# A change to a kernel

A Trainium2 kernel in Tile. Each change is traced through the code before it is run; then its result is given, and at the end why.

## The inputs

From the reference program:

~~~python
kernel_name = 'mk_conv_seq_d4_conv_nchw512_3b5af4'
~~~

The reference program's inputs, by name, type and shape:

~~~text
x: float32 [8, 512, 32, 32]
L0_conv_Wf: float32 [64, 512]
L0_conv_bf: float32 [64]
L0_conv_gamma_f: float32 [64]
L0_conv_beta_f: float32 [64]
L0_conv_Wg: float32 [64, 512]
L0_conv_bg: float32 [64]
L0_conv_gamma_g: float32 [64]
L0_conv_beta_g: float32 [64]
L0_conv_Wh: float32 [64, 512]
L0_conv_bh: float32 [64]
L0_conv_Wv: float32 [512, 64]
L0_conv_bv: float32 [512]
L1_conv_gamma: float32 [512]
L1_conv_beta: float32 [512]
L1_conv_wq: float32 [512, 512]
L1_conv_bq: float32 [512]
L1_conv_wk: float32 [512, 512]
L1_conv_bk: float32 [512]
L1_conv_wv: float32 [512, 512]
L1_conv_bv: float32 [512]
L1_conv_wp: float32 [512, 512]
L1_conv_bp: float32 [512]
L2_conv_W_w: float32 [384, 512]
L2_conv_W_b: float32 [384]
L2_conv_Z_w: float32 [512, 128]
L2_conv_bn_gamma: float32 [512]
L2_conv_bn_beta: float32 [512]
L2_conv_bn_mean: float32 [512]
L2_conv_bn_var: float32 [512]
L3_conv_rsign_bias: float32 [512]
L3_conv_W: float32 [512, 512]
L3_conv_bn_gamma: float32 [512]
L3_conv_bn_beta: float32 [512]
L3_conv_bn_mean: float32 [512]
L3_conv_bn_var: float32 [512]
L3_conv_pr_slope: float32 [512]
L3_conv_pr_shift: float32 [512]
L3_conv_pr_bias: float32 [512]
~~~

## The kernel

This version passes the check below. Parts that the changes do not touch are left out, as marked.

~~~python
from contextlib import ExitStack
import concourse.bass as bass
import concourse.tile as tile
from concourse import mybir
from concourse._compat import with_exitstack
from concourse.masks import make_identity
F32 = mybir.dt.float32
BF16 = mybir.dt.bfloat16
I32 = mybir.dt.int32
AF = mybir.ActivationFunctionType
ALU = mybir.AluOpType
AX = mybir.AxisListType
PSUM = bass.MemoryType.PSUM
P = 128
B = 8
C = 512
N = 1024
CC = C // P
NT = N // P
HF = 512
NH = N // HF
NTH = HF // P
MID = 64
NPAIR = B // 2
EPS = 1e-5
GROUP = 16
VEC512 = [
# ... lines 28 to 36 left out
    "L2_conv_bn_var",
    "L3_conv_rsign_bias",
    "L3_conv_bn_gamma",
    "L3_conv_bn_beta",
    "L3_conv_bn_mean",
    "L3_conv_bn_var",
    "L3_conv_pr_slope",
    "L3_conv_pr_shift",
    "L3_conv_pr_bias",
]
VEC64 = [
    "L0_conv_bf",
    "L0_conv_bg",
    "L0_conv_gamma_f",
    "L0_conv_gamma_g",
    "L0_conv_beta_f",
    "L0_conv_beta_g",
]
COL = {n: 4 * i for i, n in enumerate(VEC512)}
COL.update({n: 4 * len(VEC512) + i for i, n in enumerate(VEC64)})
COL["L2_conv_W_b"] = 4 * len(VEC512) + len(VEC64)
NCOL = COL["L2_conv_W_b"] + 2
NSTEP = 11
GUARD = 1e20
RATIO = 8.0
EBUFS = 8
@with_exitstack
def kernel_body(
    ctx: ExitStack,
    tc: tile.TileContext,
    x: bass.AP,
    w_fg: bass.AP,
    w_h: bass.AP,
    w_v0: bass.AP,
    w_q: bass.AP,
    w_k: bass.AP,
    w_v: bass.AP,
    w_p: bass.AP,
# ... lines 75 to 80 left out
):
    nc = tc.nc
    mm = nc.tensor.matmul
    const = ctx.enter_context(tc.tile_pool(name="const", bufs=1))
    wpool = ctx.enter_context(tc.tile_pool(name="weights", bufs=1))
    keep = ctx.enter_context(tc.tile_pool(name="keep", bufs=1))
    xpool = ctx.enter_context(tc.tile_pool(name="x", bufs=2))
    stat = ctx.enter_context(tc.tile_pool(name="stat", bufs=2))
    spin = ctx.enter_context(tc.tile_pool(name="spin", bufs=2))
    fpool = ctx.enter_context(tc.tile_pool(name="f", bufs=2))
    dram = ctx.enter_context(tc.tile_pool(name="dram", bufs=1, space=bass.MemoryType.DRAM))
    psum = {}
    def wide():
        return psum["wide"].tile([P, N], F32, tag="wide", name="wide")
    def quad():
        return psum["bank"].tile([P, 4, P], F32, tag="bank", name="quad")
    def bank():
        return psum["bank"].tile([P, HF], F32, tag="bank", name="bank")
    def psum_pools(stack, wides, banks):
        psum.clear()
        for name, n in (("wide", wides), ("bank", banks)):
            if n:
                psum[name] = stack.enter_context(
                    tc.tile_pool(name=f"{name}{n}", bufs=n, space=PSUM, reuse_waits="tile")
                )
    def load_x(b):
        t = xpool.tile([P, CC, N], F32, tag="x", name="xt")
        src = x[b].rearrange("(cc p) n -> p cc n", p=P)
        for cc in range(CC):
            nc.sync.dma_start(out=t[:, cc, :], in_=src[:, cc, :])
        return t
    def half(i):
        return bass.ts(i, HF)
    def side(i):
        return slice(i * MID, (i + 1) * MID)
    sbw = {}
    def load_w(name, src, shape, pool=wpool, eng=nc.sync, tag=None):
        t = pool.tile(shape, F32, tag=tag or name, name=name)
        eng.dma_start(out=t, in_=src)
        sbw[name] = t
        return t
    early = ctx.enter_context(ExitStack())
    psum_pools(early, 2, 4)
    a1 = early.enter_context(tc.tile_pool(name="a1", bufs=1))
    load_w("fg", w_fg, [P, CC, P], a1, nc.scalar)
    first = load_x(0)
    load_w("h", w_h, [P, CC, MID], a1, nc.scalar)
    ident = const.tile([P, P], F32, tag="ident", name="ident")
    make_identity(nc, ident)
    def block_ones(size, value, name):
        n = P // size
        member = const.tile([P, n], F32, tag=name + "_m", name=name + "_m")
        nc.vector.tensor_reduce(
            member, ident.rearrange("p (g j) -> p g j", j=size), AX.X, ALU.add
        )
        t = const.tile([P, n, size], F32, tag=name, name=name)
        nc.vector.tensor_scalar(
            t, member.unsqueeze(2).to_broadcast([P, n, size]), value, None, ALU.mult
        )
        return t.rearrange("p g j -> p (g j)")
    mask2 = block_ones(MID, 1.0, "mask2")
    gmat = block_ones(GROUP, 1.0 / GROUP, "gmat")
    fold = a1.tile([P, 2, MID], F32, tag="fold", name="fold")
    for i in range(2):
        nc.vector.tensor_tensor(fold[:, i, :], ident[:, 0:MID], ident[:, MID:P], ALU.add)
    nc.vector.tensor_scalar(fold, fold, 0.5, None, ALU.mult)
    fold = fold.rearrange("p g j -> p (g j)")
    ct = const.tile([P, NCOL], F32, tag="ct", name="ct")
    nc.scalar.dma_start(out=ct, in_=cols)
    bg_row = const.tile([P, P], F32, tag="bg_row", name="bg_row")
    nc.gpsimd.dma_start(out=bg_row, in_=rows[MID + C :].partition_broadcast(P))
    bvc = const.tile([P, CC], F32, tag="bvc", name="bvc")
    nc.gpsimd.dma_start(out=bvc, in_=rows[MID : MID + C].rearrange("(cc p) -> p cc", p=P))
    bhc = const.tile([P, 1], F32, tag="bhc", name="bhc")
    wv2 = const.tile([P, C], F32, tag="wv2", name="wv2")
    for i in range(2):
        both = side(i)
        nc.gpsimd.dma_start(out=bhc[both, :], in_=rows[0:MID].rearrange("(p o) -> p o", o=1))
        nc.gpsimd.dma_start(out=wv2[both, :], in_=w_v0)
    quarters = const.tile([P, NSTEP], F32, tag="quarters", name="quarters")
    for s in range(NSTEP):
        nc.gpsimd.memset(quarters[:, s : s + 1], 0.25**s)
    def vec(name):
        return ct[:, COL[name] : COL[name] + CC]
    def col(name, i):
        return ct[:, COL[name] + i : COL[name] + i + 1]
    def rsqrt_eps(pool, var, n, name):
        v = pool.tile([P, n], F32, tag=name + "_v", name=name + "_v")
        r = pool.tile([P, n], F32, tag=name + "_r", name=name + "_r")
        e = pool.tile([P, n], F32, tag=name + "_e", name=name + "_e")
        nc.vector.tensor_scalar(v, var, EPS, None, ALU.add)
        nc.scalar.activation(e, v, AF.Sqrt)
        nc.vector.reciprocal(r, e)
        nc.vector.tensor_tensor(e, r, r, ALU.mult)
        nc.vector.tensor_tensor(e, e, v, ALU.mult)
        nc.vector.tensor_scalar(e, e, -0.5, 1.5, ALU.mult, ALU.add)
        nc.vector.tensor_tensor(r, r, e, ALU.mult)
        return r
    f_dram = [dram.tile([P, HF], F32, name=f"f_dram{b}") for b in range(B)]
    gm = [keep.tile([P, 3, P], F32, tag=f"gm{j}", name=f"gm{j}") for j in range(NPAIR)]
    sw3 = wpool.tile([P, CC, C], BF16, tag="sw3", name="sw3")
    sa3 = const.tile([P, CC], F32, tag="sa3", name="sa3")
    cb3 = const.tile([P, CC], F32, tag="cb3", name="cb3")
    inv2 = const.tile([P, CC], F32, tag="inv2", name="inv2")
    bb2 = const.tile([P, CC], F32, tag="bb2", name="bb2")
    wu = wpool.tile([P, CC, C], F32, tag="wu", name="wu")
    wo = wpool.tile([P, CC, C], F32, tag="wo", name="wo")
    bu = const.tile([P, CC], F32, tag="bu", name="bu")
    bo = const.tile([P, CC], F32, tag="bo", name="bo")
    bvo = const.tile([P, CC], F32, tag="bvo", name="bvo")
    su = wpool.tile([P, 3, 2, C // 2], F32, tag="su", name="su")
    so = wpool.tile([P, 3, 2, C // 2], F32, tag="so", name="so")
    order = [B - 2, B - 1] + list(range(B - 2))
    resident, pvs = {}, {}
    def evacuate(k, dst, ps, bias):
        if k % 2:
            nc.scalar.activation(dst, ps, AF.Identity, bias=bias)
        else:
            nc.vector.tensor_scalar(dst, ps, bias, None, ALU.add)
    def load_f(b):
        t = fpool.tile([P, HF], F32, tag="f", name="fb")
        nc.sync.dma_start(out=t, in_=f_dram[b])
        return t
    def weights0(b):
        rr = side(b % 2)
        ps = bank()
        mm(out=ps, lhsT=gm[b // 2][rr, 0, :], rhs=wv2[rr, :], start=True, stop=True)
        t = fpool.tile([P, C], F32, tag="pv", name="pv", bufs=2)
        if b % 2:
            nc.vector.tensor_copy(t, ps)
        else:
            nc.scalar.copy(t, ps)
        return t
    def quarters_of(t, rows, cols):
        return [t[:, rows[k], cols[m]] for m in range(2) for k in range(2)]
    def sums_of(a, more):
        a11, a12, a21, a22 = a
        s1, s2, s4 = more
        tt = nc.vector.tensor_tensor
        tt(s1, a21, a22, ALU.add)
        tt(s2, s1, a11, ALU.subtract)
        tt(a21, a11, a21, ALU.subtract)
        tt(s4, a12, s2, ALU.subtract)
        return {"A11": a11, "A12": a12, "A22": a22, "S1": s1, "S2": s2, "S3": a21, "S4": s4}
    def differences_of(b, more):
        b11, b12, b21, b22 = b
        t1, t2, t4 = more
        tt = nc.vector.tensor_tensor
        tt(t1, b12, b11, ALU.subtract)
        tt(t2, b22, t1, ALU.subtract)
        tt(b12, b22, b12, ALU.subtract)
        tt(t4, b21, t2, ALU.subtract)
        return {"B11": b11, "B21": b21, "B22": b22, "T1": t1, "T2": t2, "T3": b12, "T4": t4}
    def seven(term, c11, c12, c21, c22, b1=None, b2=None, exp=None):
        def move(dst, ps, bias):
            if bias is None:
                nc.scalar.copy(dst, ps)
            else:
                nc.scalar.activation(dst, ps, AF.Identity, bias=bias)
        def plus(ps, bias, u, dst):
            if bias is None:
                nc.vector.tensor_tensor(dst, ps, u, ALU.add)
            else:
                nc.vector.scalar_tensor_tensor(dst, ps, bias, u, ALU.add, ALU.add)
# ... lines 245 to 269 left out
    def product_of(lt, rhs, view=None, parts=1):
        def term(ps, ka, kb, first, last):
            fresh = ps is None
            if fresh:
# ... lines 274 to 288 left out
    def enter(xt, f, pv):
        st = stat.tile([P, CC, NH, 6], F32, tag="st1", name="st1")
        mv = stat.tile([P, CC, 2], F32, tag="mv1", name="mv1")
        for oc in range(CC):
# ... lines 293 to 309 left out
        ps = bank()
        mean = stat.tile([P, CC], F32, tag="mean1", name="mean1")
        dev = stat.tile([P, CC], F32, tag="dev1", name="dev1")
        nc.vector.tensor_tensor(mv[:, :, 0], mv[:, :, 0], bo, ALU.subtract)
        mm(out=ps[:, 0:CC], lhsT=gmat, rhs=mv[:, :, 0], start=True, stop=True)
# ... lines 315 to 319 left out
        ps = bank()
        mm(out=ps[:, 0:CC], lhsT=gmat, rhs=dev, start=True, stop=True)
        sc = rsqrt_eps(stat, ps[:, 0:CC], CC, "r1")
        bi = stat.tile([P, CC], F32, tag="bi1", name="bi1")
# ... lines 324 to 330 left out
    def normal(env, xt):
        sc, bi = norm
        ht = env["big"].tile([P, CC, N], F32, tag="h", name="h")
        for cc in range(CC):
            s1, b1 = sc[:, cc : cc + 1], bi[:, cc : cc + 1]
            if cc % 2:
                nc.scalar.activation(ht[:, cc, :], xt[:, cc, :], AF.Identity, bias=b1, scale=s1)
            else:
                nc.vector.tensor_scalar(ht[:, cc, :], xt[:, cc, :], s1, b1, ALU.mult, ALU.add)
        return ht
    chunks = [slice(0, 2), slice(2, 4)]
    def split_h(env, ht):
        hs = env["big"].tile([P, 3, 2, HF], F32, tag="hs", name="hs")
        b = [ht[:, chunks[k], half(n)] for k in range(2) for n in range(2)]
        return differences_of(b, [hs[:, i] for i in range(3)])
    def make_u(env, hb, got):
        ut = env["big"].tile([P, CC, N], F32, tag="uv", name="ut")
# ... lines 348 to 362 left out
        us = env["big"].tile([P, 3, 2, HF], F32, tag="us", name="us")
# ... lines 364 to 381 left out
    def scores1(env, hb, ua, es):
        scale = float(C) ** -0.5
        esum = env["small"].tile([P, N], F32, tag="esum", name="esum", bufs=1)
        for i in range(NTH):
            lo, hi = (env["e"].tile([P, N], F32, tag="e", name="e") for _ in range(2))
# ... lines 387 to 402 left out
    def values1(env, xt, vt, es, r, more):
        tt = nc.vector.tensor_tensor
        small = env["small"]
# ... lines 406 to 413 left out
        )
        def group(ps, a, e, r_, first, last):
            for t in range(NTH):
                mm(
                    out=ps,
                    lhsT=a[:, t, bass.ts(r_, P)],
                    rhs=e[t],
                    start=first and t == 0,
                    stop=last and t == NTH - 1,
                    skip_group_check=True,
                )
        def scaled(dst, oc, h):
            nc.vector.tensor_tensor(dst, dst, r[:, h, :], ALU.mult)
            xs = xt[:, oc, half(h)]
            nc.gpsimd.tensor_tensor(xs, xs, dst, ALU.add)
        def temp(k):
            return small.tile([P, HF], F32, tag=("half_a", "half_b")[k], name="o_" + "ab"[k])
# ... lines 431 to 461 left out
        for i in range(2):
            group(pc[i], a11, e11, i, True, False)
            nc.scalar.copy(p5[i], pc[i])
            yield
        for i in range(2):
            group(pc[i], a12, e22, i, False, True)
            d = temp(i)
            tt(d, pc[i], u[i], ALU.add)
# ... lines 470 to 472 left out
        for i in range(2):
            group(pd[i], a21, e12, i, True, False)
            tt(p5[i], p5[i], u[i], ALU.add)
            tt(p5[i], pd[i], p5[i], ALU.add)
            scaled(p5[i], 2 + i, 1)
            yield
        for i in range(2):
            group(pd[i], a22, e21, i, False, True)
            tt(u[i], pd[i], u[i], ALU.add)
            scaled(u[i], 2 + i, 0)
            yield
    def project2(env, xt, fill=lambda h: None):
        big = env["big"]
        tpg = big.tile([P, 3, N], F32, tag="us", name="tpg")
        tt, pt = tpg[:, 0:1, :], tpg[:, 1:2, :]
        gt = tpg[:, 2, :].rearrange("p (t c) -> p t c", c=P)
        for h in reversed(range(NH)):
            for i, dst in enumerate((tt, pt)):
                ps = bank()
                for cc in range(CC):
                    mm(
                        out=ps,
                        lhsT=sbw["tpg"][:, cc, bass.ts(i, P)],
                        rhs=xt[:, cc, half(h)],
                        start=cc == 0,
                        stop=cc == CC - 1,
                    )
                evacuate(i, dst[:, 0, half(h)], ps, col("L2_conv_W_b", i))
                fill(h)
            ps = bank().rearrange("p (t c) -> p t c", c=P)
            for i in range(4):
                for cc in range(CC):
                    mm(
                        out=ps[:, i, :],
                        lhsT=xt[:, cc, bass.ts(4 * h + i, P)],
                        rhs=sbw["tpg"][:, cc, 2 * P : 3 * P],
                        start=cc == 0,
                        stop=cc == CC - 1,
                    )
            nc.vector.tensor_tensor(
                gt[:, bass.ts(h, 4), :], ps, bg_row.unsqueeze(1).to_broadcast([P, 4, P]), ALU.add
            )
            fill(h)
        return tt, pt, gt
    def close2(env, xt, att, h, r=None):
        for oc in range(CC):
            ps = bank()
            mm(out=ps, lhsT=sbw["z"][:, bass.ts(oc, P)], rhs=att, start=True, stop=True)
            z = env["small"].tile([P, HF], F32, tag="half_b", name="z")
            if r is None:
                nc.scalar.copy(z, ps)
            else:
                nc.vector.tensor_tensor(z, ps, r, ALU.mult)
            nc.scalar.activation(
                z, z, AF.Identity, bias=bb2[:, oc : oc + 1], scale=inv2[:, oc : oc + 1]
            )
            xs = xt[:, oc, half(h)]
            nc.gpsimd.tensor_tensor(xs, xs, z, ALU.add)
    def leave(env, xt, dst, fill=lambda h: None):
        small = env["small"]
        for h in range(NH):
            sg = env["e"].tile([P, CC, HF], BF16, tag="e", name="sg")
            for cc in range(CC):
                nc.scalar.activation(
                    sg[:, cc, :],
                    xt[:, cc, half(h)],
                    AF.Sign,
                    bias=col("L3_conv_rsign_bias", cc),
                )
            for oc in range(CC):
                cb = cb3[:, oc : oc + 1]
                ps = bank()
                for cc in range(CC):
                    mm(
                        out=ps,
                        lhsT=sw3[:, cc, bass.ts(oc, P)],
                        rhs=sg[:, cc, :],
                        start=cc == 0,
                        stop=cc == CC - 1,
                    )
                t = small.tile([P, HF], F32, tag="half_a", name="t3")
                up = small.tile([P, HF], F32, tag="half_b", name="up3")
                nc.vector.scalar_tensor_tensor(
                    t, ps, sa3[:, oc : oc + 1], xt[:, oc, half(h)], ALU.mult, ALU.add
                )
                nc.scalar.activation(up, t, AF.Relu, bias=cb)
                nc.vector.tensor_scalar(t, t, cb, 0.0, ALU.add, ALU.min)
                nc.vector.scalar_tensor_tensor(
                    t, t, col("L3_conv_pr_slope", oc), up, ALU.mult, ALU.add
                )
                nc.scalar.activation(up, t, AF.Identity, bias=col("L3_conv_pr_bias", oc))
                nc.sync.dma_start(out=dst[:, oc, half(h)], in_=up)
                fill(h)
    def channels(ap):
        return ap.rearrange("(cc p) n -> p cc n", p=P)
    def scores2(env, pt, tt, fill):
        es, esum = [], None
        for t in range(NT):
            e = env["e"].tile([P, N], F32, tag="e", name="e")
            for h in range(NH):
                ps = bank()
                mm(
                    out=ps,
                    lhsT=pt[:, 0, bass.ts(t, P)],
                    rhs=tt[:, 0, half(h)],
                    start=True,
                    stop=True,
                )
                nc.scalar.activation(e[:, half(h)], ps, AF.Exp, scale=float(P) ** -0.5)
            if t == 1:
                esum = env["small"].tile([P, N], F32, tag="esum", name="esum", bufs=1)
                nc.vector.tensor_tensor(esum, es[0], e, ALU.add)
            elif t:
                nc.vector.tensor_tensor(esum, esum, e, ALU.add)
            es.append(e)
            fill(t)
        return es, esum
    def inverse_sums(env, esum, row):
        ps = bank()
        for h in range(NH):
            mm(
                out=ps[side(h), :],
                lhsT=ones2[:, 0:MID],
                rhs=esum[:, half(h)],
                start=True,
                stop=True,
            )
        r = env["small"].tile([P, HF], F32, tag="rsum", name="rsum", bufs=1)
        nc.vector.reciprocal(r, ps)
        full = env["small"].tile([P, NH, HF], F32, tag="rfull", name="rfull", bufs=1)
        for h in range(NH):
            for i in range(2):
                nc.sync.dma_start(out=full[side(i), h, :], in_=r[side(h), :])
        for h in range(NH):
            nc.sync.dma_start(
                out=guard[4 * row : 4 * row + 4, h, :],
                in_=r[h * MID : h * MID + 1, :].rearrange("o (a b) -> o a b", b=P),
            )
        return full
    def entering(n):
        b = order[n]
        f = load_f(b)
        def steps():
            while b // 2 not in ready:
                next(behind)
            if b % 2 == 0:
                for i in (b, b + 1):
                    pvs[i] = weights0(i)
            yield from enter(resident[b], f, pvs.pop(b))
        return steps()
    def fast(env, n, hb, ua):
        b = order[n]
        xt = resident.pop(b)
        more = n + 1 < B
        ahead = entering(n + 1) if more else iter(())
        count = [0]
        def chore(every):
            count[0] += 1
            if count[0] % every == 0:
                next(behind, None)
        es = [None] * NT
        for k, _ in enumerate(scores1(env, hb, ua, es)):
            if k >= 7 and k % 3 == 0:
                next(ahead, None)
            chore(2)
# ... lines 638 to 640 left out
        vt = env["big"].tile([P, NT, C], F32, tag="uv", name="vt")
        r = None
        for _ in make_v(hb, vt):
            if r is None:
                r = inverse_sums(env, esum, n)
            chore(2)
        scratch = env["big"].tile([P, 3, N], F32, tag="us", name="scratch")
        got = []
        steps = iter(())
        for k, _ in enumerate(values1(env, xt, vt, es, r, scratch)):
            chore(2)
            if k == 5 and more:
                nxt = resident[order[n + 1]]
                hb = split_h(env, normal(env, nxt))
        if more:
            steps = make_u(env, hb, got)
        def fill(k=1):
            for _ in range(k):
                next(steps, None)
        tt, pt, gt = project2(env, xt, lambda h: fill(1 - h))
        es, esum = scores2(env, pt, tt, lambda t: fill(t % 2))
        atts = []
        for h in range(NH):
            ps = bank()
            for t in range(NT):
                mm(
                    out=ps,
                    lhsT=gt[:, t, :],
                    rhs=es[t][:, half(h)],
                    start=t == 0,
                    stop=t == NT - 1,
                )
            att = env["small"].tile([P, HF], F32, tag="half_a", name="att")
            nc.scalar.copy(att, ps)
            atts.append(att)
            if h == 0:
                r = inverse_sums(env, esum, B + n)
        close2(env, xt, atts[0], 0, r[:, 0, :])
        fill()
        close2(env, xt, atts[1], 1, r[:, 1, :])
        fill(2)
        leave(env, xt, channels(out[b]), lambda h: fill(1 - h))
        for _ in steps:
            pass
        if n + 2 < B and order[n + 2] not in resident:
            resident[order[n + 2]] = load_x(order[n + 2])
        return hb, got[0] if more else None
    def chain(j, split):
        ff, gg, gh = (gm[j][:, i, :] for i in range(3))
        tr = spin.tile([P, NSTEP + 1], F32, tag="tr", name="tr")
        def column(name):
            return spin.tile([P, 1], F32, tag=name, name=name)
        def products(a, at):
            ps = [bank()] if not split else [bank(), bank()]
            pa, pb = ps[0][:, 0:P], ps[-1][:, 0:P] if split else ps[0][:, P : 2 * P]
            mm(out=pa, lhsT=at, rhs=a, start=True, stop=True)
            mm(out=pb, lhsT=a, rhs=at, start=True, stop=True)
            return ps[0], pa, pb
        def evict(got, r=None, again=None, full=None):
            both, pa, pb = got
            cur = spin.tile([P, 2, P], F32, tag="cur", name="cur")
            parts = [(cur[:, 0], pa), (cur[:, 1], pb)]
            if not split:
                parts = [(cur.rearrange("p i c -> p (i c)"), both[:, 0 : 2 * P])]
            for i, (dst, ps) in enumerate(parts):
                if r is None:
                    if i or not split:
                        nc.scalar.copy(dst, ps)
                    else:
                        nc.vector.tensor_copy(dst, ps)
                elif i:
                    nc.scalar.activation(dst, ps, AF.Copy, scale=full)
                elif again is None:
                    nc.vector.tensor_scalar(dst, ps, r, None, ALU.mult)
                else:
                    nc.vector.tensor_scalar(dst, ps, r, again, ALU.mult, ALU.mult)
            return cur
        def diagonal(u, v):
            d = spin.tile([P, P], F32, tag="diag", name="diag", bufs=1)
            t = column("tj")
            nc.vector.tensor_tensor(d, u, v, ALU.mult)
            nc.vector.tensor_reduce(t, d, AX.X, ALU.add)
            return t
        def total(t, s):
            ps = bank()
            mm(out=ps[:, 0:1], lhsT=mask2, rhs=t, start=True, stop=True)
            nc.vector.tensor_copy(tr[:, s : s + 1], ps[:, 0:1])
# ... lines 728 to 742 left out
        for s in range(1, NSTEP + 1):
            cur = evict(products(cur[:, 0], cur[:, 1]))
            yield
            got = products(cur[:, 0], cur[:, 1])
            if t is None:
                cur = evict(got)
            else:
                total(t, s - 1)
                r, r2, r4 = column("r"), column("r2"), column("r4")
# ... lines 752 to 755 left out
                cur = evict(got, r2, r2, r4)
            t = diagonal(cur[:, 0], ident)
            yield
        total(t, NSTEP)
        ln = spin.tile([P, NSTEP], F32, tag="ln", name="ln")
# ... lines 761 to 763 left out
        nc.vector.tensor_reduce(rsig, ln, AX.X, ALU.add)
        nc.scalar.activation(rsig, rsig, AF.Exp, scale=-0.125)
        nc.vector.tensor_tensor(rsig, rsig, root, ALU.mult)
        for i in range(2):
            rr = side(i)
            nc.vector.tensor_scalar(
                ff[rr, :].rearrange("p (i c) -> p i c", c=MID),
                gh[rr, rr].unsqueeze(1).to_broadcast([MID, 2, MID]),
                rsig[rr, :],
                None,
# ... lines 774 to 779 left out
    def chains():
        for j in rest:
            yield from chain(j, False)
    behind = chains()
    env = {}
    a2 = early.enter_context(tc.tile_pool(name="a2", bufs=2))
    fs, gs = ([a1.tile([P, HF], F32, tag=f"{n}{b}", name=f"{n}{b}") for b in range(B)] for n in "fg")
    ht_pair = [a1.tile([P, NT, P], F32, tag=f"ht{j}", name=f"ht{j}") for j in range(NPAIR)]
    st = a1.tile([P, 2, B, 6], F32, tag="st", name="st")
    def turn(b, src, dst, k):
        tp = quad()
        for i in range(4):
            nc.tensor.transpose(tp[:, i, :], src[:, bass.ts(i, P)], ident)
        to = dst.rearrange("p (h t) c -> p h t c", t=4)[:, :, :, side(b % 2)]
        tp = tp.rearrange("p t (h c) -> p h t c", c=MID)
        if k:
            nc.scalar.copy(to, tp)
        else:
            nc.vector.tensor_copy(to, tp)
    def sign_weights():
        w3 = sbw["w3"]
        absw = a1.tile([P, 2, C], F32, tag="absw", name="absw")
        for cc in range(CC):
            nc.scalar.activation(sw3[:, cc, :], w3[:, cc, :], AF.Sign)
            nc.scalar.activation(absw[:, min(cc, 1), :], w3[:, cc, :], AF.Abs)
            if cc:
                nc.vector.tensor_tensor(absw[:, 0, :], absw[:, 0, :], absw[:, 1, :], ALU.add)
        return absw[:, 0, :]
    def scale_signs(total):
        ones = a1.tile([P, 1], F32, tag="ones", name="ones")
        nc.vector.memset(ones, 1.0)
        ps = bank()
        for oc in range(CC):
            mm(
                out=ps[:, oc : oc + 1],
                lhsT=total[:, bass.ts(oc, P)],
                rhs=ones,
                start=True,
                stop=True,
            )
        a = rsqrt_eps(a1, vec("L3_conv_bn_var"), CC, "r3")
        nc.vector.tensor_tensor(a, a, vec("L3_conv_bn_gamma"), ALU.mult)
        nc.vector.tensor_tensor(cb3, a, vec("L3_conv_bn_mean"), ALU.mult)
        nc.vector.tensor_tensor(cb3, vec("L3_conv_bn_beta"), cb3, ALU.subtract)
        nc.vector.tensor_tensor(cb3, cb3, vec("L3_conv_pr_shift"), ALU.subtract)
        nc.vector.scalar_tensor_tensor(sa3, ps[:, 0:CC], 1.0 / C, a, ALU.mult, ALU.mult)
        a = rsqrt_eps(a1, vec("L2_conv_bn_var"), CC, "r2")
        nc.vector.tensor_tensor(inv2, a, vec("L2_conv_bn_gamma"), ALU.mult)
        nc.vector.tensor_tensor(bb2, inv2, vec("L2_conv_bn_mean"), ALU.mult)
        nc.vector.tensor_tensor(bb2, vec("L2_conv_bn_beta"), bb2, ALU.subtract)
    later = {
        1: [("w3", w_3, a1)],
        2: [("q", w_q, a1)],
        3: [("k", w_k, a1)],
        4: [("v", w_v, a1)],
        6: [("z", w_z, wpool), ("tpg", w_tpg, wpool)],
    }
    shapes = {"z": [P, C], "tpg": [P, CC, 3 * P]}
    w0 = [sbw["fg"][:, :, 0:MID], sbw["fg"][:, :, MID:], sbw["h"]]
    last = None
    for b in range(B):
        xt = load_x(b) if b else first
        for name, src, pool in later.get(b, ()):
            load_w(name, src, shapes.get(name, [P, CC, C]), pool)
# ... lines 844 to 846 left out
        def products(i, cc):
            for h in range(NH):
                mm(
                    out=banks[i][side(h), :],
                    lhsT=w0[i][:, cc, :],
                    rhs=xt[:, cc, half(h)],
                    start=cc == 0,
                    stop=cc == CC - 1,
                )
# ... lines 856 to 859 left out
        for i in range(3):
# ... lines 861 to 863 left out
            if i == 0:
                nc.scalar.copy(fs[b], banks[i])
                nc.vector.bn_stats(st[:, 0, b, :], fs[b])
            elif i == 1:
                nc.vector.tensor_copy(gs[b], banks[i])
                nc.vector.bn_stats(st[:, 1, b, :], gs[b])
                if last is not None:
                    turn(last[0], last[1], ht_pair[last[0] // 2], 0)
        hraw = a2.tile([P, HF], F32, tag="hraw", name="hraw")
        nc.scalar.activation(hraw, banks[2], AF.Identity, bias=bhc)
        last = b, hraw
        if b == 3:
            total3 = sign_weights()
# ... lines 877 to 879 left out
    def natural(name, tag):
        t = nat[name] = a1.tile([P, CC, C], F32, tag=tag, name="nat_" + name)
# ... lines 882 to 894 left out
    def product(lt, rhs, dst):
        for i in range(CC // 2):
            ps = wide()
            for k in range(2):
                for oc in range(CC):
                    mm(
                        out=ps[:, half(k)],
                        lhsT=lt[:, oc, bass.ts(2 * i + k, P)],
                        rhs=rhs[:, oc, :],
                        start=oc == 0,
                        stop=oc == CC - 1,
                    )
                    if k == 0 or oc < CC - 1:
                        yield
            to = dst[:, 2 * i : 2 * i + 2, :].rearrange("p o c -> p (o c)")
            if i % 2:
                nc.vector.tensor_copy(to, ps)
            else:
                nc.scalar.copy(to, ps)
            yield
    def biases():
        ps = bank()
        for cc in range(CC):
            for oc in range(CC):
                mm(
                    out=ps[:, cc : cc + 1],
                    lhsT=nat["k"][:, oc, bass.ts(cc, P)],
                    rhs=col("L1_conv_bq", oc),
                    start=oc == 0,
                    stop=oc == CC - 1,
                )
            if cc == 1:
                yield
        nc.vector.tensor_copy(bu, ps[:, 0:CC])
        yield
        ps = bank()
        for oc in range(CC):
            for cc in range(CC):
                mm(
                    out=ps[:, oc : oc + 1],
                    lhsT=sbw["p"][:, cc, bass.ts(oc, P)],
                    rhs=bvc[:, cc : cc + 1],
                    start=cc == 0,
                    stop=cc == CC - 1,
                )
            if oc == 1:
                yield
        nc.vector.tensor_tensor(bo, ps[:, 0:CC], vec("L1_conv_bp"), ALU.add)
        nc.vector.tensor_tensor(bvo, bo, vec("L0_conv_bv"), ALU.add)
        yield
    def gram(j, i, lt, rhs):
        ps = bank()
# ... lines 947 to 958 left out
    def turned_pair(j):
        ft = a2.tile([P, NT, P], F32, tag="ft", name="ft")
        gt = a2.tile([P, NT, P], F32, tag="gt", name="gt")
        for src, dst in ((fs, ft), (gs, gt)):
            for i in range(2):
                turn(2 * j + i, src[2 * j + i], dst, i)
            yield ft, gt
    def grams(j):
        for ft, gt in turned_pair(j):
            yield
        for i, lt, rhs in ((0, ft, ft), (1, gt, gt), (2, ht_pair[j], gt)):
            yield from gram(j, i, lt, rhs)
    def relu(b, i):
        t = (fs, gs)[i][b]
        nc.scalar.activation(t, t, AF.Relu, bias=bi0[:, i : i + 1], scale=sc0[:, i : i + 1])
        if i == 0:
            nc.sync.dma_start(out=f_dram[b], in_=t)
    mv = a1.tile([P, 2, 2], F32, tag="mv", name="mv")
    mean = a1.tile([P, 2], F32, tag="mean", name="mean")
    dev = a1.tile([P, 2], F32, tag="dev", name="dev")
    for i in range(2):
        nc.vector.bn_aggr(mv[:, i, :], st[:, i, :, :])
    nat_q = natural("q", "w3")
    next(nat_q)
    turn(last[0], last[1], ht_pair[last[0] // 2], 0)
    ps = bank()
    mm(out=ps[:, 0:2], lhsT=fold, rhs=mv[:, :, 0], start=True, stop=True)
    nc.vector.tensor_copy(mean, ps[:, 0:2])
    nc.vector.tensor_tensor(dev, mv[:, :, 0], mean, ALU.subtract)
    nc.vector.tensor_tensor(dev, dev, dev, ALU.mult)
    nc.vector.tensor_tensor(dev, dev, mv[:, :, 1], ALU.add)
    ps = bank()
    mm(out=ps[:, 0:2], lhsT=fold, rhs=dev, start=True, stop=True)
    sc0 = rsqrt_eps(a1, ps[:, 0:2], 2, "r0")
    bi0 = a1.tile([P, 2], F32, tag="bi0", name="bi0")
    m0 = a1.tile([P, 2], F32, tag="m0", name="m0")
    c0 = COL["L0_conv_bf"]
    bias, gamma, beta = (ct[:, c0 + 2 * i : c0 + 2 * i + 2] for i in range(3))
    nc.vector.tensor_tensor(sc0, sc0, gamma, ALU.mult)
    nc.vector.tensor_tensor(m0, mean, bias, ALU.add)
    nc.vector.tensor_tensor(bi0, bias, m0, ALU.subtract)
    nc.vector.tensor_tensor(bi0, bi0, sc0, ALU.mult)
    nc.vector.tensor_tensor(bi0, bi0, beta, ALU.add)
# ... lines 1002 to 1004 left out
            relu(2 * jl + k, i)
    next(nat_q)
    nat_k = natural("k", "q")
    next(nat_k)
    next(nat_k)
    def filler():
        yield from natural("v", "k")
        load_w("p", w_p, [P, CC, C], a1, tag="v")
        yield from gram(jl, 2, ht_pair[jl], gtl)
        yield from product(nat["q"], nat["k"], wu)
        cols2 = [slice(0, C // 2), slice(C // 2, C)]
        weights["u"] = sums_of(quarters_of(wu, chunks, cols2), [su[:, i] for i in range(3)])
        for j in rest:
            yield from grams(j)
        yield from biases()
        yield from product(nat["v"], sbw["p"], wo)
        weights["o"] = sums_of(quarters_of(wo, chunks, cols2), [so[:, i] for i in range(3)])
    for ftl, gtl in turned_pair(jl):
        pass
    for i, t in ((0, ftl), (1, gtl)):
        for _ in gram(jl, i, t, t):
            pass
    todo = filler()
    relus = iter([(2 * j + k, i) for j in rest for i in range(2) for k in range(2)])
    with tc.manual_schedule(engines={mybir.EngineType.PE}):
        for _ in chain(jl, True):
            for _ in range(2):
# ... lines 1032 to 1036 left out
        for k in range(CC + 2):
            next(steps)
            for _ in range(3 if k < CC else 5):
                next(todo, None)
        for _ in todo:
            pass
    early.close()
    late = ctx.enter_context(tc.tile_pool(name="late", bufs=1))
    ones2 = late.tile([P, P], F32, tag="ones2", name="ones2")
    nc.vector.memset(ones2, 1.0)
    guard = late.tile([2 * B * 4, NH, P], F32, tag="guard", name="guard")
    bad = late.tile([1, 1], I32, tag="bad", name="bad")
    with ExitStack() as main:
        psum_pools(main, 0, 8)
        big = main.enter_context(tc.tile_pool(name="big", bufs=1, reuse_waits="tile"))
        epool = main.enter_context(tc.tile_pool(name="epool", bufs=EBUFS))
        small = main.enter_context(tc.tile_pool(name="small", bufs=3))
        env.update({"big": big, "e": epool, "small": small})
        got = []
        hb = split_h(env, normal(env, resident[order[0]]))
# ... lines 1057 to 1062 left out
        fine = small.tile([g, NH, P], F32, tag="half_a", name="fine")
        other = small.tile([g, NH, P], F32, tag="half_b", name="other")
        nbad = small.tile([g, 1], F32, tag="nbad", name="nbad")
# ... lines 1066 to 1068 left out
        for h in range(NH):
# ... lines 1070 to 1073 left out
            nc.vector.tensor_tensor(fine[one, h, :], fine[one, h, :], other[one, h, :], ALU.mult)
        nc.vector.tensor_reduce(nbad, fine.rearrange("p h n -> p (h n)"), AX.X, ALU.min)
        nc.vector.tensor_scalar(nbad, nbad, -1.0, 1.0, ALU.mult, ALU.add)
        ps = bank()
        mm(out=ps[0:1, 0:1], lhsT=nbad, rhs=ones2[0:g, 0:1], start=True, stop=True)
        nc.vector.tensor_copy(bad, ps[0:1, 0:1])
    def attention(env, scores, scale, apply):
        at = None
        for t in range(NT):
# ... lines 1083 to 1085 left out
            top = small.tile([P, 1], F32, tag="top", name="top")
            tot = small.tile([P, 1], F32, tag="tot", name="tot")
            e = env["e"].tile([P, N], F32, tag="e", name="e")
# ... lines 1089 to 1093 left out
            if t % NTH == 0:
                at = env["big"].tile([P, NT, HF], F32, tag="at", name="at")
# ... lines 1096 to 1106 left out
    def general(env, xt, b, dst):
# ... lines 1108 to 1110 left out
        ut = env["big"].tile([P, CC, N], F32, tag="u", name="u")
        vt = env["big"].tile([P, NT, C], F32, tag="v", name="v")
        for oc in range(CC):
# ... lines 1114 to 1124 left out
        for t in range(NT):
            ps = bank()
            for cc in range(CC):
                mm(
                    out=ps,
                    lhsT=ht[:, cc, bass.ts(t, P)],
                    rhs=wo[:, cc, :],
                    start=cc == 0,
# ... lines 1133 to 1135 left out
        def rows1(ps, t):
            for h in range(NH):
                for cc in range(CC):
                    mm(
                        out=ps[:, half(h)],
                        lhsT=ut[:, cc, bass.ts(t, P)],
                        rhs=ht[:, cc, half(h)],
                        start=cc == 0,
                        stop=cc == CC - 1,
                    )
        def apply1(h, at):
            for oc in range(CC):
                ps = bank()
                for t in range(NT):
                    mm(
                        out=ps,
                        lhsT=vt[:, t, bass.ts(oc, P)],
                        rhs=at[:, t, :],
                        start=t == 0,
                        stop=t == NT - 1,
                    )
                xs = xt[:, oc, half(h)]
                nc.vector.tensor_tensor(xs, ps, xs, ALU.add)
        attention(env, rows1, float(C) ** -0.5, apply1)
        tt, pt, gt = project2(env, xt)
        def rows2(ps, t):
            for h in range(NH):
                mm(
                    out=ps[:, half(h)],
                    lhsT=tt[:, 0, bass.ts(t, P)],
                    rhs=pt[:, 0, half(h)],
                    start=True,
                    stop=True,
                )
        def apply2(h, at):
            ps = bank()
            for t in range(NT):
                mm(out=ps, lhsT=gt[:, t, :], rhs=at[:, t, :], start=t == 0, stop=t == NT - 1)
            att = env["small"].tile([P, HF], F32, tag="half_a", name="att")
            nc.scalar.copy(att, ps)
            close2(env, xt, att, h)
        attention(env, rows2, float(P) ** -0.5, apply2)
        leave(env, xt, dst)
    again = nc.values_load(bad, min_val=0, max_val=P)
    with tc.If(again > 0):
        with (
            ExitStack() as stack,
            tc.tile_pool(name="gbig", bufs=1) as big,
            tc.tile_pool(name="gepool", bufs=2) as epool,
            tc.tile_pool(name="gsmall", bufs=1) as small,
        ):
            env = {"big": big, "e": epool, "small": small}
            psum_pools(stack, 2, 4)
            for a in weights.values():
                nc.vector.tensor_tensor(a["S3"], a["A11"], a["S3"], ALU.subtract)
            for b in range(B):
                xt = load_x(b)
                general(env, xt, b, channels(out[b]))
def kernel(**inputs):
    import numpy as np
    import concourse.bacc as bacc
    from concourse.bass_utils import run_bass_kernel_spmd
    def turned(w):
        o, i = w.shape
        return np.ascontiguousarray(w.T.reshape(i // P, P, o).transpose(1, 0, 2))
# ... lines 1201 to 1218 left out
    }
    nc = bacc.Bacc("TRN2", target_bir_lowering=False, num_devices=1)
    args = [
        nc.dram_tensor(f"in_{n}", v.shape, mybir.dt.from_np(v.dtype), kind="ExternalInput").ap()
        for n, v in given.items()
    ]
    args.append(nc.dram_tensor("out_0", (B, C, N), F32, kind="ExternalOutput").ap())
    with tile.TileContext(nc) as tc:
        kernel_body(tc, *args)
    r = run_bass_kernel_spmd(nc, [{f"in_{n}": v for n, v in given.items()}], core_ids=[0])
    return r.results[0]["out_0"].reshape(B, C, 32, 32)
~~~

## The check

Each version is built for the chip and then run in the instruction-level simulator with its race detector on. The run must end, and the outputs must be finite and agree with the reference within bounds. A version can fail by a data race, a semaphore race, a deadlock, NaN or inf, wrong values, a read of memory that it has not written, or a refusal by the build. The simulator fills memory that was never written with NaN and refuses most reads of bytes that still belong to an earlier tile. Tile gives a tile its slot at its first write; tiles of one tag take their slots in the order in which the code first writes them, while other ready work may be reordered; a deadlock over slots is found when the kernel is built. The race detector takes semaphore waits and drains, with what follows from them, as order. Queue order serves between TensorE's matmuls and transposes, except in the row-tile case below; on another engine it does not order a compute instruction's write after an earlier compute instruction's read, whatever the distance. It also counts as data races, when nothing orders them, two engines on one PSUM bank and 32-partition quadrant, reads included; two matmuls from different row tiles of one tiling mode into one bank and quadrant; and two Pool instructions in which different Q7 cores both read or both write the same 16 partitions, the cores being counted from each operand's start partition. A wait on an engine's compute instruction covers its earlier compute instructions. Most reads of SBUF or PSUM bytes last written under another tensor's name are refused, padding included.

## Change 1, to the kernel above

~~~diff
--- before.py
+++ after.py
@@ -5,7 +5,7 @@
 from concourse._compat import with_exitstack
 from concourse.masks import make_identity
 F32 = mybir.dt.float32
-BF16 = mybir.dt.bfloat16
+F16 = mybir.dt.float16
 I32 = mybir.dt.int32
 AF = mybir.ActivationFunctionType
 ALU = mybir.AluOpType
@@ -59,6 +59,8 @@
 NSTEP = 11
 GUARD = 1e20
 RATIO = 8.0
+PACK = 1026.0
+ROUND = 1.5 * 2.0**23
 EBUFS = 8
 @with_exitstack
 def kernel_body(
@@ -178,7 +180,12 @@
         return r
     f_dram = [dram.tile([P, HF], F32, name=f"f_dram{b}") for b in range(B)]
     gm = [keep.tile([P, 3, P], F32, tag=f"gm{j}", name=f"gm{j}") for j in range(NPAIR)]
-    sw3 = wpool.tile([P, CC, C], BF16, tag="sw3", name="sw3")
+    sw3 = wpool.tile([P, CC, C // 2], F16, tag="sw3", name="sw3")
+    round3 = const.tile([P, 1], F32, tag="round3", name="round3")
+    nc.gpsimd.memset(round3, ROUND)
+    ps3 = const.tile([P, CC], F32, tag="ps3", name="ps3")
+    pb3 = const.tile([P, CC], F32, tag="pb3", name="pb3")
+    rb3 = const.tile([P, CC], F32, tag="rb3", name="rb3")
     sa3 = const.tile([P, CC], F32, tag="sa3", name="sa3")
     cb3 = const.tile([P, CC], F32, tag="cb3", name="cb3")
     inv2 = const.tile([P, CC], F32, tag="inv2", name="inv2")
@@ -514,55 +521,59 @@
             )
             fill(h)
         return tt, pt, gt
-    def close2(env, xt, att, h, r=None):
+    def close2(env, xt, att, h, r=None, last=False):
         for oc in range(CC):
             ps = bank()
             mm(out=ps, lhsT=sbw["z"][:, bass.ts(oc, P)], rhs=att, start=True, stop=True)
+            xs = xt[:, oc, half(h)]
+            if r is None:
+                nc.vector.tensor_tensor(xs, ps, xs, ALU.add)
+                continue
             z = env["small"].tile([P, HF], F32, tag="half_b", name="z")
-            if r is None:
-                nc.scalar.copy(z, ps)
-            else:
-                nc.vector.tensor_tensor(z, ps, r, ALU.mult)
-            nc.scalar.activation(
-                z, z, AF.Identity, bias=bb2[:, oc : oc + 1], scale=inv2[:, oc : oc + 1]
-            )
-            xs = xt[:, oc, half(h)]
-            nc.gpsimd.tensor_tensor(xs, xs, z, ALU.add)
+            nc.vector.tensor_tensor(z, ps, r, ALU.mult)
+            eng = nc.vector if last and oc % 2 else nc.gpsimd
+            eng.tensor_tensor(xs, xs, z, ALU.add)
     def leave(env, xt, dst, fill=lambda h: None):
         small = env["small"]
         for h in range(NH):
-            sg = env["e"].tile([P, CC, HF], BF16, tag="e", name="sg")
+            sg = env["e"].tile([P, CC, HF], F16, tag="e", name="sg")
             for cc in range(CC):
                 nc.scalar.activation(
-                    sg[:, cc, :],
-                    xt[:, cc, half(h)],
-                    AF.Sign,
-                    bias=col("L3_conv_rsign_bias", cc),
+                    sg[:, cc, :], xt[:, cc, half(h)], AF.Sign, bias=rb3[:, cc : cc + 1]
                 )
-            for oc in range(CC):
-                cb = cb3[:, oc : oc + 1]
+            for j in range(CC // 2):
                 ps = bank()
                 for cc in range(CC):
                     mm(
                         out=ps,
-                        lhsT=sw3[:, cc, bass.ts(oc, P)],
+                        lhsT=sw3[:, cc, bass.ts(j, P)],
                         rhs=sg[:, cc, :],
                         start=cc == 0,
                         stop=cc == CC - 1,
                     )
-                t = small.tile([P, HF], F32, tag="half_a", name="t3")
-                up = small.tile([P, HF], F32, tag="half_b", name="up3")
-                nc.vector.scalar_tensor_tensor(
-                    t, ps, sa3[:, oc : oc + 1], xt[:, oc, half(h)], ALU.mult, ALU.add
-                )
-                nc.scalar.activation(up, t, AF.Relu, bias=cb)
-                nc.vector.tensor_scalar(t, t, cb, 0.0, ALU.add, ALU.min)
-                nc.vector.scalar_tensor_tensor(
-                    t, t, col("L3_conv_pr_slope", oc), up, ALU.mult, ALU.add
-                )
-                nc.scalar.activation(up, t, AF.Identity, bias=col("L3_conv_pr_bias", oc))
-                nc.sync.dma_start(out=dst[:, oc, half(h)], in_=up)
-                fill(h)
+                y2 = small.tile([P, HF], F32, tag="half_a", name="y2")
+                y1 = small.tile([P, HF], F32, tag="half_a", name="y1")
+                nc.scalar.activation(y2, ps, AF.Identity, bias=round3, scale=1.0 / PACK)
+                nc.vector.tensor_scalar(y2, y2, ROUND, None, ALU.subtract)
+                nc.vector.scalar_tensor_tensor(y1, y2, -PACK, ps, ALU.mult, ALU.add)
+                for y, oc in ((y1, j), (y2, j + 2)):
+                    nc.vector.scalar_tensor_tensor(
+                        y, y, sa3[:, oc : oc + 1], xt[:, oc, half(h)], ALU.mult, ALU.add
+                    )
+                    up = small.tile([P, HF], F32, tag="half_b", name="up3")
+                    nc.scalar.activation(up, y, AF.Relu, bias=cb3[:, oc : oc + 1])
+                    nc.scalar.activation(
+                        y,
+                        y,
+                        AF.Identity,
+                        bias=pb3[:, oc : oc + 1],
+                        scale=col("L3_conv_pr_slope", oc),
+                    )
+                    nc.vector.scalar_tensor_tensor(
+                        y, up, ps3[:, oc : oc + 1], y, ALU.mult, ALU.add
+                    )
+                    nc.sync.dma_start(out=dst[:, oc, half(h)], in_=y)
+                    fill(h)
     def channels(ap):
         return ap.rearrange("(cc p) n -> p cc n", p=P)
     def scores2(env, pt, tt, fill):
@@ -675,9 +686,9 @@
             atts.append(att)
             if h == 0:
                 r = inverse_sums(env, esum, B + n)
-        close2(env, xt, atts[0], 0, r[:, 0, :])
+        close2(env, xt, atts[0], 0, r[:, 0, :], not more)
         fill()
-        close2(env, xt, atts[1], 1, r[:, 1, :])
+        close2(env, xt, atts[1], 1, r[:, 1, :], not more)
         fill(2)
         leave(env, xt, channels(out[b]), lambda h: fill(1 - h))
         for _ in steps:
@@ -798,12 +809,15 @@
             nc.vector.tensor_copy(to, tp)
     def sign_weights():
         w3 = sbw["w3"]
+        sign = a1.tile([P, CC, C], F16, tag="sign", name="sign")
         absw = a1.tile([P, 2, C], F32, tag="absw", name="absw")
         for cc in range(CC):
-            nc.scalar.activation(sw3[:, cc, :], w3[:, cc, :], AF.Sign)
+            nc.scalar.activation(sign[:, cc, :], w3[:, cc, :], AF.Sign)
             nc.scalar.activation(absw[:, min(cc, 1), :], w3[:, cc, :], AF.Abs)
             if cc:
                 nc.vector.tensor_tensor(absw[:, 0, :], absw[:, 0, :], absw[:, 1, :], ALU.add)
+        lo, hi = sign[:, :, 0 : C // 2], sign[:, :, C // 2 :]
+        nc.vector.scalar_tensor_tensor(sw3, hi, PACK, lo, ALU.mult, ALU.add)
         return absw[:, 0, :]
     def scale_signs(total):
         ones = a1.tile([P, 1], F32, tag="ones", name="ones")
@@ -827,6 +841,19 @@
         nc.vector.tensor_tensor(inv2, a, vec("L2_conv_bn_gamma"), ALU.mult)
         nc.vector.tensor_tensor(bb2, inv2, vec("L2_conv_bn_mean"), ALU.mult)
         nc.vector.tensor_tensor(bb2, vec("L2_conv_bn_beta"), bb2, ALU.subtract)
+        nc.vector.tensor_tensor(rb3, vec("L3_conv_rsign_bias"), bb2, ALU.add)
+        nc.vector.tensor_tensor(cb3, cb3, bb2, ALU.add)
+        slope = vec("L3_conv_pr_slope")
+        nc.vector.tensor_scalar(ps3, slope, -1.0, 1.0, ALU.mult, ALU.add)
+        nc.vector.tensor_tensor(pb3, slope, cb3, ALU.mult)
+        nc.vector.tensor_tensor(pb3, pb3, vec("L3_conv_pr_bias"), ALU.add)
+    def scale_z():
+        rep = a1.tile([P, CC, P], F32, tag="absw", name="rep")
+        nc.vector.tensor_copy(rep, inv2.unsqueeze(2).to_broadcast([P, CC, P]))
+        ps = bank()
+        for oc in range(CC):
+            mm(out=ps[:, bass.ts(oc, P)], lhsT=rep[:, oc, :], rhs=ident, start=True, stop=True)
+        nc.vector.tensor_tensor(sbw["z"], sbw["z"], ps, ALU.mult)
     later = {
         1: [("w3", w_3, a1)],
         2: [("q", w_q, a1)],
@@ -1014,9 +1041,11 @@
         yield from product(nat["q"], nat["k"], wu)
         cols2 = [slice(0, C // 2), slice(C // 2, C)]
         weights["u"] = sums_of(quarters_of(wu, chunks, cols2), [su[:, i] for i in range(3)])
+        scale_z()
+        yield
+        yield from biases()
         for j in rest:
             yield from grams(j)
-        yield from biases()
         yield from product(nat["v"], sbw["p"], wo)
         weights["o"] = sums_of(quarters_of(wo, chunks, cols2), [so[:, i] for i in range(3)])
     for ftl, gtl in turned_pair(jl):
~~~

### Trace

1. Hunks in order.
 - Constants: `BF16` replaced by `F16`; `PACK = 1026.0` and `ROUND = 1.5 * 2.0**23` added.
 - Allocations: `sw3` becomes [P, 4, 256] F16; `round3`, `ps3`, `pb3`, `rb3` are new in `const`; a Pool memset fills `round3`.
 - `close2`: `r is None` adds PSUM straight into `xt`; otherwise `z` (tag half_b) is added on Pool or Vector; the inv2/bb2 affine is gone.
 - `leave`: two packed products per half instead of four; `y2` and `y1` both take tag half_a, `up3` takes half_b.
 - `fast`: passes `not more` to `close2`.
 - `sign_weights`: new a1 tile `sign`, then one packing instruction into `sw3`.
 - `scale_signs`: writes `rb3`, `ps3`, `pb3` and shifts `cb3`.
 - `scale_z`: `rep` on tag absw, one bank, rewrites `sbw["z"]`.
 - `filler`: calls `scale_z`, and moves `biases` ahead of the grams.

2. Is the packed weight exact? `sw3 = hi * PACK + lo` with signs in {-1, 0, 1} gives magnitudes 1025, 1026, 1027, 1 or 0. These are integers below 2048, exact in fp16. A sum over 512 inputs is at most 525,824, exact in fp32 PSUM.

3. Does the unpacking return the right integers? `scale=1.0 / PACK` gives hi_sum + lo_sum/1026, and |lo_sum| ≤ 512 keeps the fraction at or below 0.49903. Near 1.5·2^23 the fp32 spacing is 1, so adding `round3` rounds to hi_sum. `tensor_scalar(y2, y2, ROUND, None, ALU.subtract)` is exact, and `y2 * -PACK + ps` is lo_sum. For j = 0 the columns 0:128 hold channels 0..127 (lo) and 256..383 (hi), matching `((y1, j), (y2, j + 2))`; j = 1 gives chunks 1 and 3. Values agree.

4. Does the algebra survive dropping bb2 from `xt`? `rb3` is the sign bias plus bb2, and `cb3` gains bb2 after its earlier terms. With v = y + cb3, the output is relu(v)·(1 − slope) + slope·y + slope·cb3 + pr_bias, which is the old PReLU plus bias. It closes at `pb3 = slope * cb3 + pr_bias`.

5. Does `scale_z` scale the right columns? `rep[:, oc, :]` holds inv2[k, oc] across its free axis. Against `ident` the product at [m, n] is inv2[n, oc], placed in columns oc·128 + n, the output channel of z. The four matmuls with `start=True` share one bank on disjoint columns and none accumulates later; the PSUM page of the Trainium skill says `first_mm` clears bits, not data. The whole 2 KiB of `rep` is written by `tensor_copy` before it is read. The call of `scale_signs`, which writes inv2, is in left-out lines, so its place is not seen.

6. Space in the early phase. Printed a1 after the change: fg 2048, h 1024, fold 512, fs/gs 32768, ht 16384, st 384, absw 4096, sign 4096, w3/q/k/v 32768, small columns about 480, giving 94560 B. a2 is 2 × 10240 = 20480. Relative to the old shared base, `sw3` saves 2048 and the four constants add about 128: net 113120. The old main phase, on the same base, held big 57344, epool 32768, small at least 22528, late 1568 and nbad 96: 114304. That phase fitted, so the printed early tiles fit by at least 1184 B. Left-out tiles remain unseen; no overflow is shown.

7. Bank pressure from the moved `biases`: it holds one bank over a yield. The split chain takes at most three banks between its yields (`products` two, `total` one), and those are evicted by Scalar and Vector without later PE work. Four banks cover it. The body of `gram` and the inner loop are partly left out. `bo` is now written earlier than before, which suits `enter`. `sbw["p"]` is loaded before this point in `filler`.

8. `close2` engines: Pool's operands `xs` and `z` are SBUF; the PSUM operand appears only in Vector instructions, one each. That is legal under the PSUM rule that GpSimd cannot touch it. Tile orders Vector's and Pool's adds on `xt` against later readers.

9. Slots in `leave`, in the main path. `small` is opened with `bufs=3`. Trip h = 0, j = 0: `y2` takes a half_a slot at its activation, `y1` a second at the `scalar_tensor_tensor`. For j = 1 the new `y2` takes the third slot, and the new `y1` waits for an older tile, which is freed by its own DMA out. None of those DMAs needs the later tile, so three slots suffice.

10. Is `leave` called with another pool? `general` ends with `leave(env, xt, dst)`, and its env is built under `with tc.If(again > 0):` from `tc.tile_pool(name="gsmall", bufs=1) as small`. No hunk touches that pool, and neither `small.tile` call for `y2` or `y1` overrides `bufs`. So in that path half_a has exactly one slot.

11. Trip b = 0, h = 0, j = 0 in that path. The activation into `y2` takes the only half_a slot. `tensor_scalar(y2, y2, ROUND, ...)` keeps it. The next half_a write is `nc.vector.scalar_tensor_tensor(y1, y2, -PACK, ps, ALU.mult, ALU.add)`, the first write of `y1`, and it needs a slot. `y2` can be released only after all its accessors, and this very instruction reads `y2`. Later accessors are the `(y2, j + 2)` body and its `dma_start(out=dst[:, oc, half(h)], in_=y)`. The write therefore waits for a release that waits for it: a cycle.

12. Could the branch not being taken at run time rescue it? Both sides of `tc.If` are scheduled while building, and a slot deadlock is found at build. The old `leave` kept one half_a (`t3`) and one half_b (`up3`) at a time, each released by its own later work, so one buffer sufficed there. The half_b tiles still work: `up3` of the first channel is last read by the final `scalar_tensor_tensor` before the second `up3` is written.

13. Weighing: arithmetic, packing, scaling and the printed space all close. The half_a cycle with one slot in the guarded path depends on no timing and is met in scheduling, before any simulation. The forecast is a deadlock over slots in `gsmall`, reported when the kernel is built.

Verdict before the run: it deadlocks (chance of passing: 3 in 100).

### Result

The version deadlocked.

~~~text
DeadlockException: Deadlock detected!
Tile xt_10276 (needed by I-10277, InstDMACopy from kernel.py::112) is waiting for a slot of tag 'x' of pool 'x' (bufs=2); all of that tag's slots are held by xt_8510, xt_9393.
Tile fb_11164 (needed by I-11165, InstDMACopy from kernel.py::209) is waiting for a slot of tag 'f' of pool 'f' (bufs=2); all of that tag's slots are held by fb_10281, fb_9398.
Tile y1_9306 (needed by I-9309, InstTensorScalarPtr from kernel.py::558) is waiting for a slot of tag 'half_a' of pool 'gsmall' (bufs=1); all of that tag's slots are held by y2_9305.
Tile bank_9400 (needed by I-9401, InstMatmult from kernel.py::214) is waiting for a slot of tag 'bank' (without tag= or offset=, a tile's tag is its name) of pool 'bank4' (bufs=4); all of that tag's slots are held by bank_9300, bank_9322, bank_9349, bank_9371.
If the tiles on a line above must be live at the same time, raise bufs= for their tag or give some of them another tag.
  line 1255, in kernel: with tile.TileContext(nc) as tc:
~~~

## Trying a fix

Steps 10 and 11 found this fault. The message shows y1_9306 waiting for tag half_a of gsmall (bufs=1), held by y2_9305. A repair can supply two slots there; bufs=2 does so, and the x, f and bank waits follow from this one.

~~~diff
--- before.py
+++ after.py
@@ -1212,5 +1212,5 @@
             tc.tile_pool(name="gbig", bufs=1) as big,
             tc.tile_pool(name="gepool", bufs=2) as epool,
-            tc.tile_pool(name="gsmall", bufs=1) as small,
+            tc.tile_pool(name="gsmall", bufs=2) as small,
         ):
             env = {"big": big, "e": epool, "small": small}
~~~

With two slots, y1 is written beside y2; the next pair waits only for DMAs out of the previous pair, so no cycle remains. The printed gsmall tags grow by about 4.2 KB. The printed guarded tiles come to roughly 94 KB, against 114304 B for the main phase. The remaining risk is a fault hidden in left-out lines or in the early phase's moved biases and new tiles. Chance of passing: 88 in 100.

The patched version passed the check.

The run confirms that two `half_a` slots let the build finish and that the outputs check; the patched version was not run on a chip. The patch cures the fault, gives up nothing of the change and costs 4160 B per partition on the printed tags. Whether the run took the guarded branch is not shown, so the pass does not by itself check that branch's values. The forecast's roughly 94 KB is 94336 B and counts the 16384 B `ht` of `normal`, whose call in `general` would be in left-out lines. It leaves out `late`, which the 114304 B include; with it the sum is 95904 B, still below.

## Why change 1 failed

The check prints the rule that a tile takes its slot at its first write; in Tile that slot frees only after all accesses of its holder. An instruction that reads one tile and first writes another of the same tag therefore needs two slots. Before the change `leave` held one half_a tile, `t3`, and one half_b tile, `up3`, at a time, so one buffer served in the guarded path.

On a chip. The build stops while the instructions are being ordered, so no program exists and nothing reaches a chip.

The trace in hindsight. The forecast was right, by the real cause. Steps 10 and 11 decided it, and they hold. The recount of steps 2, 3 and 6 agrees: 525,824, 0.49903, 94560, 113120, 114304 and the margin of 1184. Steps 5, 6 and 7 rested partly on left-out lines (the call of `scale_signs`, unseen tiles, `gram` and the inner loop). The patched version keeps all the arithmetic, the packing, `scale_z` and the moved `biases`, so those doubts close for the check; the unseen lines are the same there. Step 12's point that the guarded branch is scheduled at build is confirmed by the message.

To carry over. When a shared helper gains a second live tile on one tag, check every pool passed to it, including those of a rarely taken `If` branch. Two tiles that one instruction uses together need at least two slots of that tag.
